# A change to a kernel

A Trainium2 kernel in Tile for eight cores. Each change is traced through the code before it is run; then its result is given, and at the end why.

## The inputs

From the reference program:

~~~python
kernel_name = 'mk_sandwich_d1_jaxref_r8_31ab17'
~~~

The reference program's inputs, by name, type and shape, before any split over the cores:

~~~text
L0_attn_x: bfloat16 [8, 256, 256]
L0_attn_w_qkv: bfloat16 [3072, 256]
L0_attn_w_o: bfloat16 [256, 2048]
L0_attn_qn_g: bfloat16 [128]
L0_attn_qn_b: bfloat16 [128]
L0_attn_kn_g: bfloat16 [128]
L0_attn_kn_b: bfloat16 [128]
L0_ffn_gate_w: bfloat16 [8, 256]
L0_ffn_w_gate: bfloat16 [8, 256, 176]
L0_ffn_w_up: bfloat16 [8, 256, 176]
L0_ffn_w_down: bfloat16 [8, 176, 256]
L0_ffn_shgate_w: bfloat16 [256]
L0_ffn_shw_gate: bfloat16 [256, 352]
L0_ffn_shw_up: bfloat16 [256, 352]
L0_ffn_shw_down: bfloat16 [352, 256]
~~~

## The kernel

This version passes the check below.

~~~python
import numpy as np
import ml_dtypes
import concourse.bass as bass
import concourse.tile as tile
from concourse import mybir
from concourse.libnrt import PhysicalAddress, get_dma_mask_from_physical, logical_to_physical_core_id
BF = mybir.dt.bfloat16
HF = mybir.dt.float16
F32 = mybir.dt.float32
I32 = mybir.dt.int32
ACT = mybir.ActivationFunctionType
OP = mybir.AluOpType
AX = mybir.AxisListType
E, HE, HS = 8, 176, 352
NEH = 14
EPS = 1e-5
MAGIC = float(0x5F3759DF - (1 << 22))
def input_shard_spec():
    return {"L0_attn_x": (("core_a", "core_b", "hbm"), None, None)}
def _constants():
    eye = np.eye(128, dtype=np.float32)
    cen = eye - 1.0 / 128
    R = np.zeros((128, 128), np.float32)
    for d in range(64):
        R[d, d + 64] = -1.0
        R[d + 64, d] = 1.0
    inv = 1.0 / (1000000.0 ** (np.arange(0, 128, 2, dtype=np.float32) / 128))
    fr = np.outer(np.arange(256, dtype=np.float32), inv)
    cos = np.concatenate([np.cos(fr), np.cos(fr)], 1).T
    sin = np.concatenate([np.sin(fr), np.sin(fr)], 1).T
    i = np.arange(128)
    mask = np.where(i[None, :] > i[:, None], -1e30, 0.0).astype(np.float32)
    ones = np.full((128, 128), 1.0 / 128, np.float32)
    pack = np.concatenate([eye, cen, R.T, R, ones, cos, sin], 1)
    packb = np.concatenate([eye, np.zeros_like(mask), mask], 1)
    sel = np.zeros((128, NEH * 128), np.float32)
    for n in range(NEH * 128):
        if n < E * HE:
            sel[n // HE, n] = 1.0
        elif n < E * HE + HS:
            sel[8, n] = 1.0
    return pack.astype(np.float16), packb.astype(ml_dtypes.bfloat16), sel.astype(ml_dtypes.bfloat16)
def _send_to_rank0(tc, cc, slots, src, sem):
    total = 0
    for arm in tc.SwitchCoreId([mybir.EngineType.Pool], n=_arms()):
        rank = arm.logical % 8
        lg0 = arm.logical - rank
        p0 = logical_to_physical_core_id(lg0, arm.node_id_4, trn_type="TRN2")
        mask = get_dma_mask_from_physical(arm.pa.phys, p0)
        pa = PhysicalAddress.from_phys(p0)
        cc.remote_dma(
            slots[:, rank], src, remote_sem=sem, pid=pa.pnc, routing_id=pa.rid, dma_engine_mask=mask
        )
        total += bin(mask).count("1")
    return total
def kernel(tc, ins, outs):
    nc = tc.nc
    x_d = ins["L0_attn_x"]
    wqkv_d = ins["L0_attn_w_qkv"]
    wo_d = ins["L0_attn_w_o"]
    out_d = outs[0]
    pack_np, packb_np, sel_np = _constants()
    pack_d = nc.inline_tensor(pack_np, name="cpack")
    packb_d = nc.inline_tensor(packb_np, name="cpackb")
    sel_d = nc.inline_tensor(sel_np, name="csel")
    with (
        tc.sbuf_pool(name="const", bufs=1) as cp,
        tc.sbuf_pool(name="work", bufs=2) as wp,
        tc.psum_pool(name="psum", bufs=1) as pp,
    ):
        nc.scalar.preload_act_table_set("natural_log_exp_and_others")
        x_sb = cp.tile([128, 2, 256], BF, name="x_sb")
        for n in range(2):
            nc.sync.dma_start(out=x_sb[:, n], in_=x_d[0, n * 128:(n + 1) * 128, :])
        packa = cp.tile([128, 256], HF, name="packa")
        nc.scalar.dma_start(out=packa[:], in_=pack_d[:, 0:256])
        ident, cen = packa[:, 0:128], packa[:, 128:256]
        packc = cp.tile([128, 896], HF, name="packc")
        RT, R, ones = (packc[:, i * 128:(i + 1) * 128] for i in range(3))
        packb = cp.tile([128, 384], BF, name="packb")
        identb, mask = packb[:, 0:128], packb[:, 128:384]
        w_nat = cp.tile([128, 20, 256], BF, name="w_nat")
        wv = wqkv_d[:, :].rearrange("(b p) h -> p b h", p=128)
        nc.sync.dma_start(out=w_nat[:, 16:20], in_=wv[:, 16:20])
        vrow = cp.tile([4, 128], BF, name="vrow")
        for i, n in enumerate(("qn_g", "qn_b", "kn_g", "kn_b")):
            nc.gpsimd.dma_start(out=vrow[i:i + 1, :], in_=ins["L0_attn_" + n][:].unsqueeze(0))
        nc.scalar.dma_start(out=packb[:], in_=packb_d[:, :])
        nc.scalar.dma_start(out=packc[:], in_=pack_d[:, 256:1152])
        nc.sync.dma_start(out=w_nat[:, 0:4], in_=wv[:, 0:4])
        w_vT = cp.tile([128, 2, 512], BF, name="w_vT")
        nc.sync.dma_start(out=w_vT[:], in_=wqkv_d[2560:3072, :], transpose=True)
        nc.sync.dma_start(out=w_nat[:, 4:8], in_=wv[:, 4:8])
        nc.sync.dma_start(out=w_nat[:, 8:16], in_=wv[:, 8:16])
        w_oT = cp.tile([128, 16, 256], BF, name="w_oT")
        nc.sync.dma_start(out=w_oT[:], in_=wo_d[:, :], transpose=True)
        gw = cp.tile([128, 256], BF, name="gw")
        nc.gpsimd.memset(gw[:], 0.0)
        nc.sync.dma_start(out=gw[0:8, :], in_=ins["L0_ffn_gate_w"][:, :])
        nc.sync.dma_start(out=gw[8:9, :], in_=ins["L0_ffn_shgate_w"][:].unsqueeze(0))
        sel = cp.tile([128, NEH * 128], BF, name="sel")
        nc.sync.dma_start(out=sel[:], in_=sel_d[:, :])
        wg = cp.tile([128, 2, NEH * 128], BF, name="wg")
        wu = cp.tile([128, 2, NEH * 128], BF, name="wu")
        wd = cp.tile([128, NEH, 256], BF, name="wd")
        for w, a, b in ((wg, "w_gate", "shw_gate"), (wu, "w_up", "shw_up")):
            nc.gpsimd.memset(w[:, :, 1760:1792], 0.0)
            for c in range(2):
                nc.sync.dma_start(
                    out=w[:, c, 0:1408].rearrange("p (e h) -> p e h", e=8),
                    in_=ins["L0_ffn_" + a][:, c * 128:(c + 1) * 128, :].rearrange("e p h -> p e h"),
                )
            nc.sync.dma_start(
                out=w[:, :, 1408:1760], in_=ins["L0_ffn_" + b][:, :].rearrange("(c p) h -> p c h", p=128)
            )
        nc.gpsimd.memset(wd[:, 13, :], 0.0)
        nc.sync.dma_start(
            out=wd[:, 0:11, :],
            in_=ins["L0_ffn_w_down"][:, :, :].rearrange("e h d -> (e h) d").rearrange("(n p) d -> p n d", p=128),
        )
        shd = ins["L0_ffn_shw_down"]
        nc.sync.dma_start(out=wd[:, 11:13, :], in_=shd[0:256, :].rearrange("(n p) d -> p n d", p=128))
        nc.sync.dma_start(out=wd[0:96, 13, :], in_=shd[256:352, :])
        cbs = []
        for n in range(2):
            cb = cp.tile([128, 128], BF, name=f"cb{n}")
            nc.gpsimd.memset(cb[:], 0.0)
            cbs.append(cb)
        def mm(shape=(128, 512), dt=F32, tag="mm", bufs=3):
            return pp.tile(list(shape), dt, tag=tag, bufs=bufs, name=tag)
        def lnconst(val, name):
            t = cp.tile([128, 1], F32, name=name)
            nc.vector.memset(t[:], val)
            return t
        eps_t = lnconst(EPS, "eps_t")
        lnD_t = lnconst(-0.5 * float(np.log(128.0)), "lnD_t")
        def ln_stats(src, tag, res):
            st = wp.tile([128, 6], F32, name=tag + "st")
            mv = wp.tile([128, 2], F32, name=tag + "mv")
            h = wp.tile([128, 1], F32, name=tag + "h")
            y = wp.tile([128, 1], F32, name=tag + "y")
            a = wp.tile([128, 1], F32, name=tag + "a")
            res += [mv[:, 0:1], y[:]]
            nc.vector.bn_stats(out=st[:], in_=src)
            yield
            nc.vector.bn_aggr(out=mv[:], in_=st[:])
            yield
            nc.vector.tensor_scalar(
                out=h[:], in0=mv[:, 1:2], scalar1=EPS, scalar2=0.5, op0=OP.add, op1=OP.mult
            )
            yield
            nc.vector.tensor_scalar(
                out=y[:].bitcast(I32), in0=h[:].bitcast(I32), scalar1=-0.5, scalar2=MAGIC, op0=OP.mult, op1=OP.add
            )
            yield
            for _ in range(2):
                nc.vector.scalar_tensor_tensor(
                    out=a[:], in0=y[:], scalar=h[:], in1=y[:], op0=OP.mult, op1=OP.mult
                )
                yield
                nc.vector.scalar_tensor_tensor(
                    out=y[:], in0=a[:], scalar=1.5, in1=y[:], op0=OP.subtract, op1=OP.mult
                )
                yield
        def normalise(out, src, res):
            nc.vector.tensor_scalar(
                out=out, in0=src, scalar1=res[0], scalar2=res[1], op0=OP.subtract, op1=OP.mult
            )
        def run(*gens):
            gens = list(gens)
            while gens:
                for g in list(gens):
                    if next(g, "end") == "end":
                        gens.remove(g)
        background = []
        def tick(k=1):
            for _ in range(k):
                while background and next(background[0], "end") == "end":
                    background.pop(0)
        xT = cp.tile([128, 2, 256], HF, name="xT")
        xn = [cp.tile([128, 256], HF, name=f"xn{n}") for n in range(2)]
        def x_norm(n):
            res = []
            yield from ln_stats(x_sb[:, n], f"x{n}", res)
            normalise(xn[n][:], x_sb[:, n], res)
            yield
        def transposed(yT, y, n, copy, tag="T"):
            ps = mm((128, 2, 128), HF, tag, 1)
            for c in range(2):
                nc.tensor.transpose(ps[:, c], y[:, c * 128:(c + 1) * 128], ident)
            copy(yT[:, :, n * 128:(n + 1) * 128], ps[:])
        wT = cp.tile([128, 2, 20 * 128], HF, name="wT")
        def prep_w(b0):
            todo = []
            for hc in range(2):
                ps = mm()
                for j in range(4):
                    nc.tensor.matmul(
                        ps[:, j * 128:(j + 1) * 128], w_nat[:, b0 + j, hc * 128:(hc + 1) * 128], cen,
                        start=True, stop=True,
                    )
                todo.append(lambda copy, hc=hc, ps=ps: copy(wT[:, hc, b0 * 128:(b0 + 4) * 128], ps[:]))
            return todo
        def project4(h0, n):
            ps = mm((128, 4, 128))
            for j in range(4):
                for hc in range(2):
                    nc.tensor.matmul(
                        ps[:, j], wT[:, hc, (h0 + j) * 128:(h0 + j + 1) * 128], xT[:, hc, n * 128:(n + 1) * 128],
                        start=hc == 0, stop=hc == 1,
                    )
            return ps
        AB = {nm: cp.tile([128, 2, 256], HF, name="AB" + nm) for nm in "qk"}
        cT = cp.tile([128, 2, 256], HF, name="cT")
        bbs = {}
        def tables():
            psv = mm((128, 4), BF, "O", 1)
            nc.tensor.transpose(psv[:], vrow[:], identb[0:4, 0:4])
            vecf = cp.tile([128, 4], F32, name="vecf")
            nc.scalar.copy(vecf[:], psv[:])
            cs = packc[:, 384:896].rearrange("p (a t) -> p a t", a=2)
            def table(out, col):
                nc.gpsimd.tensor_scalar(
                    out=out, in0=cs, scalar1=vecf[:, col:col + 1], scalar2=1.0, op0=OP.mult, op1=OP.mult
                )
            table(AB["k"][:], 2)
            for i, nm in ((1, "k"), (0, "q")):
                bbs[i] = cp.tile([128, 2, 256], HF, name="bb" + nm)
                table(bbs[i][:], 2 * i + 1)
            table(AB["q"][:], 0)
        def shifts():
            psc = mm((128, 2, 256), F32, "S", 3)
            for i in range(2):
                nc.tensor.matmul(psc[:, i], ident, bbs[i][:, 0], start=True, stop=False)
                nc.tensor.matmul(psc[:, i], RT, bbs[i][:, 1], start=False, stop=True)
            nc.scalar.copy(cT[:], psc[:])
        kO = cp.tile([128, 2, 4, 256], HF, name="kO")
        def keys(n):
            ts = slice(n * 128, (n + 1) * 128)
            ps = project4(16, n)
            sq = wp.tile([128, 4, 128], BF, name="ksq")
            rb = wp.tile([128, 4, 128], F32, name="krb")
            rbb = wp.tile([128, 4, 128], HF, name="krbb")
            kn = wp.tile([128, 4, 128], HF, name="kn")
            kt = wp.tile([128, 2, 4, 128], HF, name="kt")
            hv = [slice(0, 2), slice(2, 4)]
            for s in hv:
                nc.scalar.activation(out=sq[:, s], in_=ps[:, s], func=ACT.Square)
            yield
            pvs = []
            for s in hv:
                pv = mm((128, 2, 128), F32, "S", 3)
                nc.tensor.matmul(pv[:], ones, sq[:, s], start=True, stop=True)
                pvs.append(pv)
            for s, pv in zip(hv, pvs):
                nc.scalar.activation(out=rb[:, s], in_=pv[:], func=ACT.Ln, bias=eps_t[:])
                nc.scalar.activation(out=rbb[:, s], in_=rb[:, s], func=ACT.Exp, scale=-0.5)
            yield
            for s in hv:
                nc.vector.tensor_tensor(out=kn[:, s], in0=ps[:, s], in1=rbb[:, s], op=OP.mult)
                nc.vector.tensor_tensor(
                    out=kt[:, :, s], in0=kn[:, s].unsqueeze(1).to_broadcast([128, 2, 2, 128]),
                    in1=AB["k"][:, :, ts].unsqueeze(2).to_broadcast([128, 2, 2, 128]), op=OP.mult,
                )
            yield
            ck = cT[:, 1, ts].unsqueeze(1).to_broadcast([128, 2, 128])
            for s in hv:
                for v in range(2):
                    ps2 = mm((128, 2, 128), F32, "S", 3)
                    m1, m2 = ((ident, RT), (R, ident))[v]
                    nc.tensor.matmul(ps2[:], m1, ck, start=True, stop=False)
                    nc.tensor.matmul(ps2[:], m1, kt[:, 0, s], start=False, stop=False)
                    nc.tensor.matmul(ps2[:], m2, kt[:, 1, s], start=False, stop=True)
                    if v == 0:
                        nc.vector.tensor_copy(kO[:, v, s, ts], ps2[:])
                    else:
                        nc.scalar.copy(kO[:, v, s, ts], ps2[:])
                yield
        CK = [cp.tile([128, 4, 128 * (n + 1)], HF, name=f"CK{n}") for n in range(2)]
        def shift_scores(n, half, copies):
            g0 = 2 * half
            ps = mm((128, 2, 128 * (n + 1)), F32, "S", 3)
            for j in range(2):
                nc.tensor.matmul(
                    ps[:, j], cT[:, 0, n * 128:(n + 1) * 128], kO[:, 0, g0 + j, 0:128 * (n + 1)],
                    start=j == 0, stop=j == 1,
                )
            copies[half](CK[n][:, g0:g0 + 2], ps[:])
        V = cp.tile([128, 2, 512], HF, name="V")
        def values(n, copy):
            ps = mm((128, 512), F32, "S", 3)
            for hc in range(2):
                nc.tensor.matmul(
                    ps[:], xT[:, hc, n * 128:(n + 1) * 128], w_vT[:, hc], start=hc == 0, stop=hc == 1
                )
            copy(V[:, n], ps[:])
        attnT = cp.tile([128, 16, 256], HF, name="attnT")
        class Unit:
            def __init__(self, n, g):
                self.n, self.g = n, g
                self.ts = slice(n * 128, (n + 1) * 128)
                self.K = 128 * (n + 1)
            def q_proj(self):
                self.psQ = project4(4 * self.g, self.n)
            def q_square(self):
                self.sq = wp.tile([128, 4, 128], BF, name="qsq", bufs=3)
                nc.scalar.activation(out=self.sq[:], in_=self.psQ[:], func=ACT.Square)
            def q_rope(self, a):
                if a == 0:
                    self.t12 = wp.tile([128, 2, 4, 128], HF, name="t12", bufs=3)
                nc.vector.tensor_tensor(
                    out=self.t12[:, a], in0=self.psQ[:],
                    in1=AB["q"][:, a, self.ts].unsqueeze(1).to_broadcast([128, 4, 128]), op=OP.mult,
                )
            def q_var(self):
                self.pvar = mm((128, 4), F32, "T", 1)
                for j in range(4):
                    nc.tensor.matmul(self.pvar[:, j:j + 1], self.sq[:, j], ones[:, 0:1], start=True, stop=True)
            def q_rstd(self):
                lnv = wp.tile([128, 4], F32, name="lnv")
                nc.scalar.activation(out=lnv[:], in_=self.pvar[:], func=ACT.Ln, bias=eps_t[:])
                self.rs = wp.tile([128, 4], F32, name="qrs", bufs=3)
                nc.scalar.activation(out=self.rs[:], in_=lnv[:], func=ACT.Exp, scale=-0.5, bias=lnD_t[:])
            def q_std(self):
                sd = wp.tile([128, 4], F32, name="qsd")
                nc.vector.scalar_tensor_tensor(
                    out=sd[:], in0=self.pvar[:], scalar=EPS, in1=self.rs[:], op0=OP.add, op1=OP.mult
                )
                self.dg = wp.tile([128, 4, 128], HF, name="dg", bufs=3)
                for j in range(4):
                    nc.gpsimd.tensor_scalar(
                        out=self.dg[:, j], in0=ident, scalar1=sd[:, j:j + 1], scalar2=float(np.sqrt(128.0)),
                        op0=OP.mult, op1=OP.mult,
                    )
            def scores(self, b):
                n, g, K = self.n, self.g, self.K
                if b == 0:
                    self.per = 4 if n == 0 else 2
                    self.psS = []
                    self.mx = wp.tile([128, 4], F32, name="mx")
                    self.nb = wp.tile([128, 4], F32, name="nb")
                    self.rsum = wp.tile([128, 4], F32, name="rsum")
                    self.rinv = wp.tile([128, 4], F32, name="rinv")
                    self.P = wp.tile([128, 4, 256], HF, name="P")
                    self.Pn = wp.tile([128, 4, 256], HF, name="Pn")
                per = self.per
                psS = mm((128, per, K), F32, "S", 3)
                self.psS.append(psS)
                mbc = mask[:, 256 - K:256].unsqueeze(1).to_broadcast([128, per, K])
                nc.tensor.matmul(psS[:], identb, mbc, start=True, stop=False)
                for a in range(2):
                    for j in range(per):
                        nc.tensor.matmul(
                            psS[:, j], self.t12[:, a, b * per + j], kO[:, a, g, 0:K], start=False, stop=False
                        )
                for j in range(per):
                    nc.tensor.matmul(
                        psS[:, j], self.dg[:, b * per + j], CK[n][:, g], start=False, stop=j == per - 1
                    )
            def rowmax(self, b):
                hs = slice(b * self.per, (b + 1) * self.per)
                nc.vector.reduce_max(out=self.mx[:, hs], in_=self.psS[b][:], axis=AX.X)
                tick()
                nc.vector.scalar_tensor_tensor(
                    out=self.nb[:, hs], in0=self.mx[:, hs], scalar=-1.0, in1=self.rs[:, hs], op0=OP.mult, op1=OP.mult
                )
            def exps(self, *heads):
                for h in heads:
                    nc.scalar.activation(
                        out=self.P[:, h, 0:self.K], in_=self.psS[h // self.per][:, h % self.per], func=ACT.Exp,
                        scale=self.rs[:, h:h + 1], bias=self.nb[:, h:h + 1], accum_out=self.rsum[:, h:h + 1],
                    )
            def norm(self, *heads):
                hs = slice(heads[0], heads[-1] + 1)
                nc.vector.reciprocal(out=self.rinv[:, hs], in_=self.rsum[:, hs])
                for h in heads:
                    nc.gpsimd.tensor_scalar(
                        out=self.Pn[:, h, 0:self.K], in0=self.P[:, h, 0:self.K], scalar1=self.rinv[:, h:h + 1],
                        scalar2=1.0, op0=OP.mult, op1=OP.mult,
                    )
            def flip(self):
                n = self.n
                psT = mm((128, n + 1, 4, 128), HF, "T", 1)
                for h in range(4):
                    for jt in range(n + 1):
                        nc.tensor.transpose(psT[:, jt, h], self.Pn[:, h, jt * 128:(jt + 1) * 128], ident)
                self.PT = wp.tile([128, 2, 4, 128], HF, name="PT")
                nc.vector.tensor_copy(self.PT[:, 0:n + 1], psT[:])
            def values(self):
                n, g = self.n, self.g
                psO = mm((128, 4, 128), F32, "O", 1)
                for jt in range(n + 1):
                    nc.tensor.matmul(
                        psO[:], V[:, jt, g * 128:(g + 1) * 128], self.PT[:, jt], start=jt == 0, stop=jt == n
                    )
                nc.scalar.copy(attnT[:, 4 * g:4 * g + 4, self.ts], psO[:])
        x1 = cp.tile([128, 2, 256], F32, name="x1")
        yT = cp.tile([128, 2, 256], HF, name="yT")
        gwT = cp.tile([128, 2, 16], BF, name="gwT")
        routing = {}
        def gate_weights():
            psg = mm((128, 2, 128), BF, "T", 1)
            for c in range(2):
                nc.tensor.transpose(psg[:, c], gw[:, c * 128:(c + 1) * 128], identb)
            nc.vector.tensor_copy(gwT[:], psg[:, :, 0:16])
        def project_out(n, copy):
            ts = slice(n * 128, (n + 1) * 128)
            psA = mm((128, 256), F32, "O", 1)
            for h in range(16):
                nc.tensor.matmul(psA[:], attnT[:, h, ts], w_oT[:, h], start=h == 0, stop=h == 15)
            A = wp.tile([128, 256], F32, name="A")
            nc.scalar.copy(A[:], psA[:])
            yield
            res = []
            yield from ln_stats(A[:], "a", res)
            yy = wp.tile([128, 256], F32, name="yy")
            normalise(yy[:], A[:], res)
            yield
            nc.vector.tensor_tensor(out=x1[:, n], in0=yy[:], in1=x_sb[:, n], op=OP.add)
            yield
            res = []
            yield from ln_stats(x1[:, n], "y", res)
            y = wp.tile([128, 256], HF, name="yn")
            normalise(y[:], x1[:, n], res)
            yield
            transposed(yT, y, n, copy)
            yield
            psl = mm((128, 16), F32, "O", 1)
            for c in range(2):
                nc.tensor.matmul(psl[:], yT[:, c, ts], gwT[:, c, :], start=c == 0, stop=c == 1)
            lg = cp.tile([128, 16], F32, name=f"lg{n}")
            nc.vector.tensor_copy(lg[:], psl[:])
            yield
            m8 = cp.tile([128, 8], F32, name=f"m8{n}")
            nc.vector.max(out=m8[:], in_=lg[:, 0:8])
            yield
            hm = cp.tile([128, 1], F32, name=f"hm{n}")
            nc.vector.tensor_scalar(
                out=hm[:], in0=m8[:, 0:1], scalar1=m8[:, 1:2], scalar2=-0.5, op0=OP.add, op1=OP.mult
            )
            yield
            routing[n] = lg, m8, hm
        combT = cp.tile([128, 256], BF, name="combT")
        def route(n):
            lg, m8, hm = routing[n]
            th = wp.tile([128, 9], F32, name="th")
            nc.scalar.activation(out=th[:, 0:8], in_=lg[:, 0:8], func=ACT.Tanh, bias=hm[:])
            nc.scalar.activation(out=th[:, 8:9], in_=lg[:, 8:9], func=ACT.Tanh, scale=0.5)
            wv_ = wp.tile([128, 9], F32, name="wsel")
            nc.vector.tensor_scalar(out=wv_[:], in0=th[:], scalar1=0.5, scalar2=0.5, op0=OP.mult, op1=OP.add)
            yield
            cb = cbs[n]
            nc.vector.scalar_tensor_tensor(
                out=cb[:, 0:8], in0=lg[:, 0:8], scalar=m8[:, 1:2], in1=wv_[:, 0:8], op0=OP.is_ge, op1=OP.mult
            )
            nc.vector.tensor_copy(cb[:, 8:9], wv_[:, 8:9])
            yield
            psc_ = mm((128, 128), BF, "T", 1)
            nc.tensor.transpose(psc_[:], cb[:], identb)
            nc.vector.tensor_copy(combT[:, n * 128:(n + 1) * 128], psc_[:])
            yield
        hT = cp.tile([128, NEH, 256], BF, name="hT")
        def experts(n):
            ts = slice(n * 128, (n + 1) * 128)
            blocks = [(m0, min(4, NEH - m0)) for m0 in range(0, NEH, 4)]
            sus = []
            for m0, k in blocks:
                psG = mm((128, k, 128))
                psU = mm((128, k, 128))
                for w, ps in ((wg, psG), (wu, psU)):
                    for j in range(k):
                        cs_ = slice((m0 + j) * 128, (m0 + j + 1) * 128)
                        for c in range(2):
                            nc.tensor.matmul(ps[:, j], w[:, c, cs_], yT[:, c, ts], start=c == 0, stop=c == 1)
                sg = wp.tile([128, 4, 128], BF, name="sg")
                nc.scalar.activation(out=sg[:, 0:k], in_=psG[:], func=ACT.Silu)
                su = wp.tile([128, 4, 128], BF, name="su", bufs=8)
                nc.vector.tensor_tensor(out=su[:, 0:k], in0=psU[:], in1=sg[:, 0:k], op=OP.mult)
                sus.append(su)
                yield
            eng = nc.gpsimd if n == 0 else nc.vector
            for (m0, k), su in zip(blocks, sus):
                psC = mm((128, k, 128), F32, "S", 3)
                for j in range(k):
                    cs_ = slice((m0 + j) * 128, (m0 + j + 1) * 128)
                    nc.tensor.matmul(psC[:, j], sel[:, cs_], combT[:, ts], start=True, stop=True)
                cw = wp.tile([128, 4, 128], BF, name="cw", bufs=4)
                nc.scalar.copy(cw[:, 0:k], psC[:])
                eng.tensor_tensor(out=hT[:, m0:m0 + k, ts], in0=cw[:, 0:k], in1=su[:, 0:k], op=OP.mult)
                yield
        o_sb = [cp.tile([128, 256], BF, name=f"o_sb{n}") for n in range(2)]
        def finish(n):
            ts = slice(n * 128, (n + 1) * 128)
            psD = mm((128, 256), F32, "O", 1)
            for m in range(NEH):
                nc.tensor.matmul(psD[:], hT[:, m, ts], wd[:, m], start=m == 0, stop=m == NEH - 1)
            res = []
            yield from ln_stats(psD[:], "d", res)
            yy = wp.tile([128, 256], F32, name="yy")
            normalise(yy[:], psD[:], res)
            yield
            nc.vector.tensor_tensor(out=o_sb[n][:], in0=yy[:], in1=x1[:, n], op=OP.add)
            yield
        every = [cp.tile([128, 8, 256], BF, name=f"every{n}") for n in range(2)]
        sc, ve = nc.scalar.copy, nc.vector.tensor_copy
        ordered = {mybir.EngineType.PE, mybir.EngineType.Activation, mybir.EngineType.DVE, mybir.EngineType.Pool}
        with tc.manual_schedule(engines=ordered):
            wk = prep_w(16)
            wk[0](sc), wk[1](sc)
            tables()
            run(x_norm(0), x_norm(1))
            transposed(xT, xn[0], 0, ve, "T")
            transposed(xT, xn[1], 1, ve, "O")
            units = [Unit(n, g) for n in range(2) for g in range(4)]
            u0, u1 = units[0], units[1]
            k0 = keys(0)
            next(k0)
            w0 = prep_w(0)
            w0[0](ve), w0[1](ve)
            next(k0)
            shifts()
            next(k0)
            u0.q_proj()
            w1 = prep_w(4)
            u0.q_square()
            u0.q_rope(0)
            next(k0)
            u0.q_var()
            u0.q_rstd()
            u0.q_std()
            u0.q_rope(1)
            next(k0)
            w1[0](sc), w1[1](ve)
            shift_scores(0, 0, (ve, ve))
            k1 = keys(1)
            def step(i):
                A, B, C, D = (units[j] if 0 <= j < 8 else None for j in (i + 2, i + 1, i, i - 1))
                if A:
                    A.q_proj()
                    A.q_rope(0)
                    tick()
                    A.q_rope(1)
                    tick()
                if D:
                    D.flip()
                    tick()
                if C:
                    C.exps(0, 1, 2)
                if A:
                    A.q_square()
                if C:
                    C.exps(3)
                    C.norm(0, 1)
                    tick()
                if B:
                    for b in range(1 if B.n == 0 else 2):
                        B.scores(b)
                if C:
                    C.norm(2, 3)
                    tick()
                if A:
                    A.q_var()
                    A.q_rstd()
                if B:
                    B.rowmax(0)
                    tick()
                if A:
                    A.q_std()
                    tick()
                if B and B.n:
                    B.rowmax(1)
                    tick()
                if D:
                    D.values()
            step(-1)
            values(0, sc)
            w2 = prep_w(8)
            w2[0](sc), w2[1](ve)
            shift_scores(0, 1, (ve, ve))
            step(0)
            w3 = prep_w(12)
            w3[0](sc), w3[1](ve)
            next(k1), next(k1)
            step(1)
            next(k1), next(k1), next(k1)
            step(2)
            shift_scores(1, 0, (sc, sc))
            shift_scores(1, 1, (sc, sc))
            values(1, sc)
            gate_weights()
            step(3)
            step(4)
            for e in every:
                nc.gpsimd.memset(e[:, 0, 0:1], 0.0)
            background.append(project_out(0, ve))
            step(5)
            step(6)
            step(7)
            u = units[7]
            while background:
                tick()
            e0 = experts(0)
            next(e0)
            u.flip()
            u.values()
            next(e0)
            po = project_out(1, sc)
            next(po)
            r0 = route(0)
            filler = [e0, e0, r0, r0, r0, e0, e0, e0, e0]
            for j, _ in enumerate(po):
                if j % 2 and filler:
                    next(filler.pop(0))
            for f in filler:
                next(f)
            run(route(1), finish(0), experts(1))
            run(finish(1))
        with tc.collective(
            replica_groups=[list(range(8))], shared_outs=[e[:] for e in every], sems=2
        ) as cc:
            tot = []
            for n in range(2):
                cc.remote_dma_broadcast_einops(
                    every[n][:], o_sb[n][:], remote_sem=cc.sems[n], repeat="R p f -> S p R f"
                )
            for n in range(2):
                cc.wait_inc(cc.sems[n], 16, acquire=[every[n][:]])
        for n in range(2):
            nc.sync.dma_start(
                out=out_d[:, n * 128:(n + 1) * 128, :].rearrange("r p h -> p r h"), in_=every[n][:]
            )
~~~

## The check

Each version is built for the chip and then run in the instruction-level simulator with its race detector on. The run must end, and the outputs must be finite and agree with the reference within bounds. A version can fail by a data race, a semaphore race, a deadlock, NaN or inf, wrong values, a read of memory that it has not written, or a refusal by the build. The simulator fills memory that was never written with NaN and refuses most reads of bytes that still belong to an earlier tile. Tile gives a tile its slot at its first write; tiles of one tag take their slots in the order in which the code first writes them, while other ready work may be reordered; a deadlock over slots is found when the kernel is built.

## Change 1, to the kernel above

~~~diff
--- before.py
+++ after.py
@@ -405,9 +405,12 @@
             nc.vector.tensor_copy(gwT[:], psg[:, :, 0:16])
         def project_out(n, copy):
             ts = slice(n * 128, (n + 1) * 128)
-            psA = mm((128, 256), F32, "O", 1)
+            psA = mm((128, 256))
             for h in range(16):
                 nc.tensor.matmul(psA[:], attnT[:, h, ts], w_oT[:, h], start=h == 0, stop=h == 15)
+                if h == 11:
+                    yield
+            yield
             A = wp.tile([128, 256], F32, name="A")
             nc.scalar.copy(A[:], psA[:])
             yield
@@ -460,11 +463,11 @@
             nc.vector.tensor_copy(combT[:, n * 128:(n + 1) * 128], psc_[:])
             yield
         hT = cp.tile([128, NEH, 256], BF, name="hT")
-        def experts(n):
+        blocks = [(m0, min(4, NEH - m0)) for m0 in range(0, NEH, 4)]
+        sus = {}
+        def gate_up(n):
             ts = slice(n * 128, (n + 1) * 128)
-            blocks = [(m0, min(4, NEH - m0)) for m0 in range(0, NEH, 4)]
-            sus = []
-            for m0, k in blocks:
+            for bi, (m0, k) in enumerate(blocks):
                 psG = mm((128, k, 128))
                 psU = mm((128, k, 128))
                 for w, ps in ((wg, psG), (wu, psU)):
@@ -472,21 +475,24 @@
                         cs_ = slice((m0 + j) * 128, (m0 + j + 1) * 128)
                         for c in range(2):
                             nc.tensor.matmul(ps[:, j], w[:, c, cs_], yT[:, c, ts], start=c == 0, stop=c == 1)
+                yield
                 sg = wp.tile([128, 4, 128], BF, name="sg")
                 nc.scalar.activation(out=sg[:, 0:k], in_=psG[:], func=ACT.Silu)
                 su = wp.tile([128, 4, 128], BF, name="su", bufs=8)
                 nc.vector.tensor_tensor(out=su[:, 0:k], in0=psU[:], in1=sg[:, 0:k], op=OP.mult)
-                sus.append(su)
+                sus[n, bi] = su
                 yield
-            eng = nc.gpsimd if n == 0 else nc.vector
-            for (m0, k), su in zip(blocks, sus):
+        def combine(n, eng):
+            ts = slice(n * 128, (n + 1) * 128)
+            for bi, (m0, k) in enumerate(blocks):
                 psC = mm((128, k, 128), F32, "S", 3)
                 for j in range(k):
                     cs_ = slice((m0 + j) * 128, (m0 + j + 1) * 128)
                     nc.tensor.matmul(psC[:, j], sel[:, cs_], combT[:, ts], start=True, stop=True)
                 cw = wp.tile([128, 4, 128], BF, name="cw", bufs=4)
                 nc.scalar.copy(cw[:, 0:k], psC[:])
-                eng.tensor_tensor(out=hT[:, m0:m0 + k, ts], in0=cw[:, 0:k], in1=su[:, 0:k], op=OP.mult)
+                yield
+                eng.tensor_tensor(out=hT[:, m0:m0 + k, ts], in0=cw[:, 0:k], in1=sus[n, bi][:, 0:k], op=OP.mult)
                 yield
         o_sb = [cp.tile([128, 256], BF, name=f"o_sb{n}") for n in range(2)]
         def finish(n):
@@ -494,8 +500,9 @@
             psD = mm((128, 256), F32, "O", 1)
             for m in range(NEH):
                 nc.tensor.matmul(psD[:], hT[:, m, ts], wd[:, m], start=m == 0, stop=m == NEH - 1)
+            yield
             res = []
-            yield from ln_stats(psD[:], "d", res)
+            yield from ln_stats(psD[:], f"d{n}", res)
             yy = wp.tile([128, 256], F32, name="yy")
             normalise(yy[:], psD[:], res)
             yield
@@ -530,11 +537,30 @@
             u0.q_std()
             u0.q_rope(1)
             next(k0)
-            w1[0](sc), w1[1](ve)
+            w1[0](sc), w1[1](sc)
             shift_scores(0, 0, (ve, ve))
+            u0.scores(0)
+            u0.rowmax(0)
+            u1.q_proj()
+            u1.q_rope(0)
+            u1.q_rope(1)
+            u0.exps(0, 1)
+            u1.q_square()
+            u0.exps(2, 3)
+            u1.q_var()
+            u1.q_rstd()
+            u0.norm(0, 1)
+            u0.norm(2, 3)
+            u1.q_std()
+            values(0, sc)
+            w2 = prep_w(8)
+            w2[0](sc), w2[1](ve)
+            shift_scores(0, 1, (ve, ve))
             k1 = keys(1)
-            def step(i):
+            def step(i, start=None, mid=None, end=None):
                 A, B, C, D = (units[j] if 0 <= j < 8 else None for j in (i + 2, i + 1, i, i - 1))
+                if start:
+                    start()
                 if A:
                     A.q_proj()
                     A.q_rope(0)
@@ -544,18 +570,20 @@
                 if D:
                     D.flip()
                     tick()
-                if C:
+                if i:
                     C.exps(0, 1, 2)
                 if A:
                     A.q_square()
-                if C:
+                if i:
                     C.exps(3)
                     C.norm(0, 1)
                     tick()
+                if mid:
+                    mid()
                 if B:
                     for b in range(1 if B.n == 0 else 2):
                         B.scores(b)
-                if C:
+                if i:
                     C.norm(2, 3)
                     tick()
                 if A:
@@ -572,48 +600,67 @@
                     tick()
                 if D:
                     D.values()
-            step(-1)
-            values(0, sc)
-            w2 = prep_w(8)
-            w2[0](sc), w2[1](ve)
-            shift_scores(0, 1, (ve, ve))
-            step(0)
-            w3 = prep_w(12)
-            w3[0](sc), w3[1](ve)
-            next(k1), next(k1)
-            step(1)
-            next(k1), next(k1), next(k1)
-            step(2)
-            shift_scores(1, 0, (sc, sc))
-            shift_scores(1, 1, (sc, sc))
-            values(1, sc)
-            gate_weights()
+                if end:
+                    end()
+            def after0():
+                w3 = prep_w(12)
+                w3[0](sc), w3[1](ve)
+                next(k1)
+            def in2():
+                next(k1), next(k1)
+            def after2():
+                shift_scores(1, 0, (sc, sc))
+                shift_scores(1, 1, (sc, sc))
+                values(1, sc)
+                gate_weights()
+            step(0, end=after0)
+            step(1, mid=lambda: next(k1), end=lambda: next(k1))
+            step(2, mid=in2, end=after2)
             step(3)
             step(4)
             for e in every:
                 nc.gpsimd.memset(e[:, 0, 0:1], 0.0)
-            background.append(project_out(0, ve))
-            step(5)
+            po = project_out(0, ve)
+            step(5, start=lambda: (next(po), next(po)), end=lambda: (next(po), background.append(po)))
             step(6)
+            po1 = project_out(1, sc)
+            next(po1)
+            g0 = gate_up(0)
             step(7)
-            u = units[7]
             while background:
                 tick()
-            e0 = experts(0)
-            next(e0)
-            u.flip()
-            u.values()
-            next(e0)
-            po = project_out(1, sc)
-            next(po)
+            units[7].flip()
+            next(g0)
             r0 = route(0)
-            filler = [e0, e0, r0, r0, r0, e0, e0, e0, e0]
-            for j, _ in enumerate(po):
-                if j % 2 and filler:
-                    next(filler.pop(0))
-            for f in filler:
-                next(f)
-            run(route(1), finish(0), experts(1))
+            next(r0)
+            next(g0)
+            units[7].values()
+            next(r0), next(r0)
+            c0 = combine(0, nc.gpsimd)
+            next(g0)
+            next(po1)
+            next(po1)
+            next(c0)
+            next(g0)
+            next(c0)
+            next(c0)
+            rest = [g0, g0, c0, c0, c0, g0, g0, c0, c0]
+            for j, _ in enumerate(po1):
+                if j % 2 and rest:
+                    next(rest.pop(0))
+            for r in rest:
+                next(r)
+            f0 = finish(0)
+            next(f0)
+            g1 = gate_up(1)
+            r1 = route(1)
+            next(g1)
+            next(r1), next(r1)
+            next(g1), next(g1)
+            next(r1)
+            next(g1)
+            c1 = combine(1, nc.vector)
+            run(g1, f0, c1)
             run(finish(1))
         with tc.collective(
             replica_groups=[list(range(8))], shared_outs=[e[:] for e in every], sems=2
~~~

### Trace

1. The diff, in its order.
   - `project_out`: `psA` moves from tag O (1 slot) to mm (3 slots). A yield follows the matmul of `h == 11`, and another precedes the copy to `A`.
   - `experts` becomes `gate_up` (mm tiles `psG`, `psU`; `su` in dict `sus[n, bi]`) and `combine` (tag S `psC`, `cw`, `hT`), with extra yields.
   - `finish`: one yield after the `psD` matmuls, and stats tags `d0`/`d1`.
   - Start: unit 0's scores, exps and norm, and unit 1's projection, are written out by hand. One `w1` copy moves to ScalarE.
   - `step` takes `start`, `mid` and `end`. `if C` becomes `if i`.
   - Middle: `keys(1)` is spread over steps 0 to 2, and `project_out(0)` starts inside step 5.
   - Tail: `project_out(1)` starts before `step(7)`, followed by a hand-written interleave.

2. PSUM total. Tags are mm 3, T 1, S 3, O 1, so 8 banks. `psA` is 128 x 256 fp32, 1 KiB, within one bank. The count stays at 8 banks of 2 KiB, which is what the Trainium skill's PSUM page gives.

3. Opening block. Is everything there for `u0.scores(0)`? `kO[:, :, 0, 0:128]` comes from the five `next(k0)`, `CK[0]` groups 0 and 1 from `shift_scores(0, 0, ...)`, and `t12` from `q_rope(0)` and `q_rope(1)`. `dg` comes from `u0.q_std()`. `u1.q_proj` reads wT blocks 4 to 7, which are the two `w1` copies just before. All writers precede their readers.

4. mm slots at the opening. Live before the `w1` copies: `u0.psQ` and two `w1` tiles, three of three. `psQ`'s last reader is `u0.q_rope(1)`, and both `w1` copies precede `u1.q_proj`. Then `w2` needs two slots next to `u1.psQ`, whose readers have already been written. No cycle.

5. `if i`. For `step(0)`, C is unit 0, whose exps and norms were issued by hand, so skipping is right. For i from 1 to 7, C is a unit. D is None at step 0, and unit 0 is flipped in step 1. `V[:, 0]` is written by `values(0, sc)` before that.

6. `keys(1)` is advanced five times: once in `after0`, once in `mid` and once in `end` of step 1, twice in `in2`. Tag S in step 1: unit 1's `psS` is read by `exps` before `mid`, the two `pv` tiles are read inside that same `next`, then `B.scores` takes its slot. `ps` of `keys(1)` in mm lives from `after0` to the end of step 1, beside unit 3's `psQ`. It fits. Full `kO` and `CK[1]` are complete after `after2`, before unit 4's scores in step 3. `w3` precedes unit 3's projection in step 1.

7. `project_out(0)` in step 5. `start` issues h 0 to 11, then 12 to 15, reading `attnT[:, 0..15, 0:128]`. These columns belong to units 0 to 3. In `step(i)`, D is unit i - 1, and `D.values()` writes `attnT[:, 4 * g:4 * g + 4, self.ts]`. Step 4 has D = unit 3, so all four groups are written before step 5. `psA` is held through step 5 beside unit 7's `psQ`. This closes.

8. `project_out(1)`, by the same arithmetic. The order is `step(6)`, `po1 = project_out(1, sc)`, `next(po1)`, `g0 = gate_up(0)`, `step(7)`. The first `next(po1)` runs the loop to the yield under `if h == 11`, so it issues h = 0 to 11 with `ts = 128:256`. Heads 0 to 3 come from unit 4 (n=1, g=0), whose values run in step 5. Heads 4 to 7 come from unit 5, whose values run in step 6. Heads 8 to 11 come from unit 6 (n=1, g=2), whose values need D = 6, so i = 7.

9. Does another line write `attnT[:, 8:12, 128:256]` earlier? `attnT` is allocated once in `cp` with bufs=1, and its only writer is `nc.scalar.copy(attnT[:, 4 * g:4 * g + 4, self.ts], psO[:])` in `Unit.values`. Unit 2 writes heads 8 to 11 at columns 0:128 only. There is no memset. Could dependency tracking hold the matmul back until unit 6's copy? The read is traced before that write, so the later write is ordered after the read, not the reverse. PE is also in `ordered`, so these matmuls precede step 7's `D.values()` on the queue. Four matmuls, h = 8, 9, 10 and 11, take their stationary operand from bytes nobody has written.

10. Effect. The memory holds the simulator's NaN fill. `start=h == 0` makes h = 8 to 11 accumulate into `psA`, so the whole second-half `A` would be poisoned. The second `next(po1)` only issues heads 12 to 15 after `units[7].values()`; it does not repeat 8 to 11.

11. Would the build stop on a slot cycle first? In the tail, `psA` of `po1` holds one mm slot, and `g0`'s first block takes the other two. The second `next(g0)` issues the Silu and multiply that release both, before the third `next(g0)` writes block 1. Then `next(po1)` twice copies `psA` out, before block 2 is written. Tag O: `background` is drained before `units[7].values()` takes it, and the `psO` copy follows at once. `psD` of `f0` is held while `r1` uses T and `g1` uses mm, and its readers need neither. No cycle.

12. Dict order and counts. `g0` is advanced four times plus four in `rest`, eight for four blocks. `c0` is advanced three plus five, eight. Combine block 1's multiply comes after the fourth `next(g0)`, block 2's after the sixth, block 3's after the eighth. `combT` for n=0 is ready after the third `next(r0)`. `next(f0)` then finds `hT` complete for the first half. `c1` in `run` trails `g1`, whose third block's multiply is already done and whose last comes in the first rounds of `run`, before block 3's multiply in `c1`.

13. Weighing. Slots, tags and generator counts close, and the new operands are the same kinds on the same engines. What remains is certain on every schedule: `next(po1)` before `step(7)` reads heads 8 to 11 of the second half before unit 6 writes them. The never-written read is expected to come first, with NaN in `psA` as its consequence.

Verdict before the run: it reads memory that it has not written, or goes out of bounds (chance of passing: 3 in 100).

### Result

The version read memory that it had not written, or went out of bounds.

~~~text
concourse.bass_interp.WorkerFailure: Worker process crashed during simulation: 1 (exit code 1), 2 (exit code 1), 3 (exit code 1), 4 (exit code 1), 5 (exit code 1), 6 (exit code 1), 7 (exit code 1), 8 (exit code 1)
Worker 1 raised RuntimeError: Attempt to read data for sbuf tensor attnT_167 (id: 34) accessed memory that's uninitialized
(The other workers' errors are in this exception's `raised`, and on stderr.)
~~~

## Trying a fix

Steps 8 and 9 found it: the uninitialized `attnT_167` is `attnT`, heads 8 to 11, columns 128:256, read by `next(po1)` before `step(7)`. The early part must end at unit 5's heads, so yielding at `h == 7` keeps the early start.

~~~diff
--- before.py
+++ after.py
@@ -409,5 +409,5 @@
             for h in range(16):
                 nc.tensor.matmul(psA[:], attnT[:, h, ts], w_oT[:, h], start=h == 0, stop=h == 15)
-                if h == 11:
+                if h == 7:
                     yield
             yield
~~~

Unit 5's values run in `step(6)`, so heads 0 to 7 are written before the first `next(po1)`. Heads 8 to 15 now follow `units[7].values()`. For `project_out(0)`, both parts still follow `step(4)`. The tile order and the slot counts are unchanged: `psA` plus `psG` and `psU` fill the three mm slots. The remaining risk is a fault in the rewritten tail that the crash hid; its generator counts and writers close when recounted. Chance of passing: 91 in 100.

The patched version passed the check.

The run confirms that heads 0 to 7 may be issued before `step(7)`, and that no later fault was hidden on the simulator; the patched version was not run on a chip. The patch cures the fault. It gives up issuing heads 8 to 11 ahead of the last four, since they now follow `units[7].values()`. By the code, moving the first `next(po1)` after `step(7)` would mend it too and keep `h == 11`.

## Why change 1 failed

The rule is that a read with no earlier write to its bytes has nothing to wait for: Tile orders accesses as the code traces them, so a writer traced later only waits for the reader. Before the change, `next(po)` for the second half came after `u.values()` of unit 7, and the whole head loop ran behind every writer of `attnT`. A chip would be harmed too: those matmuls would add products of stale SBUF bytes into `psA`, giving a wrong second half; not run.

The trace in hindsight. The verdict before the run was right. Step 8 decided it; step 9 closed the alternative writers and the ordering.

Step 10's "poisoned" accumulation is a consequence that the run did not reach: the simulator refused the read first, as step 13 expected.

Step 12's "whose third block's multiply is already done" is false. Before `run`, `g1` is advanced four times, two yields per block, so the multiplies of blocks 0 and 1 are done. Blocks 2 and 3 get theirs inside `run`, in its second and fourth rounds, while `c1` multiplies those blocks in its sixth and eighth, so the order still holds.

The patched version, which differs from the failing one only in the head at which the loop yields, passed, which agrees with the slot and count closings of steps 2 to 7 and 11.

To carry over. When a change starts part of an accumulation loop early in a software-pipelined kernel, map each loop index to the pipeline step that writes its operand, and check that the step is issued before the early part.
